# A change to a kernel

A Trainium2 kernel in raw Bass. Each change is traced through the code before it is run; then its result is given, and at the end why.

## The inputs

From the reference program:

~~~python
kernel_name = 'mk_vit_tower_d1_tok_img768_r4_e442e7'
~~~

The reference program's inputs, by name, type and shape:

~~~text
x: float32 [64, 3, 224, 224]
L0_tok_W: float32 [192, 768]
L0_tok_b: float32 [192]
L0_attn_qkv_w: float32 [576, 192]
L0_attn_qkv_b: float32 [576]
L0_attn_ln_g: float32 [192]
L0_attn_ln_b: float32 [192]
L0_ffn_W1: float32 [8, 768, 192]
L0_ffn_b1: float32 [8, 768]
L0_ffn_W2: float32 [8, 192, 768]
L0_ffn_b2: float32 [8, 192]
L0_ffn_Wr1: float32 [192, 192]
L0_ffn_br1: float32 [192]
L0_ffn_Wr2: float32 [8, 192]
L0_ffn_br2: float32 [8]
~~~

## The kernel

This version passes the check below. Parts that the changes do not touch are left out, as marked.

~~~python
from contextlib import ExitStack
import concourse.bass as bass
from concourse import mybir
F32 = mybir.dt.float32
F16 = mybir.dt.float16
BF16 = mybir.dt.bfloat16
U32 = mybir.dt.uint32
I32 = mybir.dt.int32
U16 = mybir.dt.uint16
ALU = mybir.AluOpType
ACT = mybir.ActivationFunctionType
AX = mybir.AxisListType
P = 128
IMAGES = 64
TOKENS = 196
DIM = 192
HI = DIM - P
# ... lines 18 to 24 left out
HALF = TOKENS // 2
# ... lines 26 to 39 left out
BODY_PAIRS = 2
BODY_STEPS = BODY_PAIRS * STEPS
BODIES = PAIRS // BODY_PAIRS
DRAIN = 3
EXPERTS = 8
HIDDEN = 768
FCH = HIDDEN // P
GT = 256
GTILES = GT // P
ROWS_ALL = IMAGES * TOKENS
FGROUPS = ROWS_ALL // GT
T = 512
TJ = T // P
NT = (2 * ROWS_ALL + EXPERTS * (T - 1)) // T
CAP = ROWS_ALL
XROW = 2 * DIM
TAIL = 8
ROW = XROW + 16
# ... lines 58 to 63 stand in the diff
    if not isinstance(value, int) or value > 0:
        eng.wait_ge(sem, value)
class Step:
    def __init__(self, body, kk, ahead):
        k = kk + ahead
        self.s = body * BODY_STEPS + k
        self.pair = body * BODY_PAIRS + k // STEPS
        self.there = not isinstance(body, int) or 0 <= self.s < ALL_STEPS
        self.q = (k // STEPS) % 2
        self.odd = k % 2
        self.group = k % GROUPS
        self.image = (k // GROUPS) % PAIR
        self.first = k % STEPS == 0
        self.before = body + (k // STEPS) // 2
class Pair:
    def __init__(self, body, kk, ahead):
        k = kk // STEPS + ahead
        self.u = body * BODY_PAIRS + k
        self.there = not isinstance(body, int) or 0 <= self.u < PAIRS
        self.q = k % 2
        self.before = body + k // 2
# ... lines 85 to 93 left out
def attention_phase(nc, x_t, w_tok, w_qk_a, w_qk_b, w_v_a, w_v_b, b_tok, b_qk, b_v, ln_cols, row_consts, ident_in,
                    h_dram, att_dram):
    ctx = ExitStack()
    with ctx:
        def sb(name, shape, dt=F32):
            return ctx.enter_context(nc.sbuf_tensor(name, shape, dt))
        def ps(name, shape, dt=F32):
            return ctx.enter_context(nc.psum_tensor(name, shape, dt))
        def sem(name):
            return ctx.enter_context(nc.semaphore(name))
# ... lines 104 to 113 left out
        wqk_bl = sb("wqk_bl", [HI, 2 * GROUPS, P], BF16)
# ... lines 115 to 117 left out
        wv_bl = sb("wv_bl", [HI, DIM], BF16)
# ... lines 119 to 124 left out
        ident = sb("ident", [P, P])
# ... lines 126 to 169 left out
        consts_set = sem("consts_set")
# ... lines 171 to 209 left out
        LOADS = [(wqk_a, w_qk_a), (wqk_b, w_qk_b), (wv_a, w_v_a), (wv_b, w_v_b), (btok, b_tok),
                 (bqk, b_qk), (bv, b_v), (lnc, ln_cols), (rowc, row_consts), (ident, ident_in)]
# ... lines 212 to 217 left out
        CONSTS = 10 + 2 + 8
        block = ctx.enter_context(nc.Block())
        @block.sync
        def _(sp):
            def load_x(pr):
                if pr.there:
                    if not isinstance(pr.u, int) or pr.u >= 2:
                        sp.wait_ge(p_ready[1], patch_uses(pr.u - 2))
                    sp.dma_start(x_buf[pr.q][:], x_t[bass.ds(pr.u, 1)].rearrange("o p c n -> (o p) c n")
# ... lines 227 to 240 left out
            def rows(dram, pr):
                return dram[bass.ds(pr.u, 1)].rearrange("o c p e -> p (o c) e")
# ... lines 243 to 276 left out
        def _(pe):
# ... lines 278 to 301 left out
            def transpose_xn(pr, n):
                if pr.there:
                    if n == 0:
                        pe.wait_ge(xn_ready, pr.u + 1)
                    bank, ready = claim(pr, n)
                    for c in range(TILES):
                        last = nc.tensor.transpose(bank[:, c * HALF:(c + 1) * HALF], xn[:, c, n, :],
                                                   ident[0:HALF, 0:HALF])
                    last.then_inc(ready, 1)
            def project_qk(pr, i):
                if pr.there:
                    if i == 0:
                        pe.wait_ge(x_split, 4 * (pr.u + 1))
                    bank, ready = claim(pr, 2 + i)
                    out = bank[:, 0:COLS]
# ... lines 317 to 320 left out
                    nc.tensor.matmul(out, wqk_bl[:, i, :], x_b[0:HI, :], start=False, stop=True).then_inc(ready, 1)
            def project_v(pr, im, tiles):
# ... lines 323 to 327 left out
                if pr.there:
                    for c in tiles:
# ... lines 330 to 336 left out
                        last = nc.tensor.matmul(out, x_b[0:HI, tokens], wv_bl[:], start=False, stop=True)
                    if c == 1:
                        last.then_inc(p_ready[im], 1)
            def transpose_back(st):
                if st.there:
# ... lines 342 to 344 left out
                    for u in range(2):
                        last = nc.tensor.transpose(m_bank[0:HALF, u * P:(u + 1) * P],
                                                   mixed[st.odd][:, u * HALF:(u + 1) * HALF], ident[:])
                    last.then_inc(back_ready, 1)
# ... lines 349 to 351 left out
            def scores(st, heads):
                if st.there:
# ... lines 354 to 356 left out
                    for hh in heads:
                        head = HG * st.group + hh
                        wait(pe, max_ready, HG * st.s + hh - 1)
                        for u in range(2):
                            last = nc.tensor.matmul(s_bank[hh % 2][0:HALF, u, 0:TOKENS],
# ... lines 362 to 364 left out
                        last.then_inc(s_ready, 1)
            def scores_less_max(st, heads):
                if st.there:
                    if heads[0] == 0:
                        pe.wait_ge(max_rows_ready, st.s + 1)
                    for hh in heads:
                        head = HG * st.group + hh
                        wait(pe, probs_ready, HG * st.s + hh - 1)
                        for v in range(2):
                            out = t_bank[hh % 2][0:HALF, v, 0:TOKENS]
                            last = nc.tensor.matmul(out, k_stack[st.q][:, head, head_cols(st, v)],
                                                    q_stack[st.q][:, head, head_cols(st)], start=True, stop=True)
                        last.then_inc(t_ready, 1)
            def mix(st):
                if st.there:
# ... lines 380 to 383 left out
                    for v in range(2):
                        for hh in range(HG):
                            last = nc.tensor.matmul(o_bank[32 * hh:32 * hh + 32, 0:TOKENS],
                                                    v_buf[st.q][:, 2 * st.image + v, HG * st.group + hh, :],
                                                    probs[st.odd][:, hh, v, :], start=(v == 0), stop=(v == 1))
                    last.then_inc(o_ready, 1)
            def transpose_max(st):
                if st.there:
                    pe.wait_ge(max_parts_ready, st.s + 1)
                    wait(pe, att_ready, st.s - 2)
                    for u in range(2):
                        last = nc.tensor.transpose(max_tr[:, u, 0:HALF], max_parts[st.odd][:, u, :],
                                                   ident16[0:HALF, 0:HALF])
                    last.then_inc(max_tr_ready, 1)
# ... lines 398 to 424 left out
            def fill_pipeline():
                first, second = Pair(0, 0, 0), Pair(0, 0, 1)
                for pr in (first, second):
# ... lines 428 to 430 left out
                    if pr is first:
                        pe.wait_ge(weights_in, 16 * len(LOADS))
                        pe.wait_ge(consts_set, CONSTS)
# ... lines 434 to 457 left out
        def _(dve):
# ... lines 459 to 471 left out
            for i in range(2):
                nc.vector.memset(v_buf[i][:], 0.0).then_inc(consts_set, 1)
                nc.vector.memset(max_parts[i][:], 0.0).then_inc(consts_set, 1)
            nc.vector.memset(padded[:], 0.0).then_inc(consts_set, 1)
            nc.vector.memset(minus_half[:], -0.5).then_inc(consts_set, 1)
            nc.vector.memset(one_eps[:], 1.0 + EPS).then_inc(consts_set, 1)
            nc.vector.memset(eps_sq[:], EPS * EPS).then_inc(consts_set, 1)
            dve.wait_ge(consts_set, 8)
            for i in range(2):
                nc.vector.memset(v_buf[i][:, :, :, HEAD_DIM:HEAD_DIM + 1], 1.0).then_inc(consts_set, 1)
            dve.wait_ge(weights_in, 16 * len(LOADS))
            nc.vector.tensor_scalar(bq_scaled[:], bqk[:, 0:GROUPS], rowc[:, 0:1], None, ALU.mult
                                    ).then_inc(consts_set, 1)
            nc.vector.tensor_copy(ident16[:], ident[:]).then_inc(consts_set, 1)
            parts = ((wqk_a, wqk_ah, wqk_al, P), (wqk_b, wqk_bh, wqk_bl, HI), (wv_a, wv_ah, wv_al, P),
                     (wv_b, wv_bh, wv_bl, HI))
            for whole, high, low, n in parts:
                nc.vector.tensor_copy(high[:], whole[:]).then_inc(consts_set, 1)
            dve.wait_ge(consts_set, CONSTS - 4)
            for whole, high, low, n in parts:
                nc.vector.tensor_tensor(low[:], whole[0:n], high[0:n], ALU.subtract).then_inc(consts_set, 1)
# ... lines 493 to 550 left out
            def split_low(pr):
                if pr.there:
                    dve.wait_ge(x_high, 2 * (pr.u + 1))
                    nc.vector.tensor_tensor(x_al[:], xt_a[:], x_ah[:], ALU.subtract).then_inc(x_split, 2)
                    nc.vector.tensor_tensor(x_b[HI:P, :], xt_b[HI:P, :], x_b[HI:P, :], ALU.subtract
# ... lines 556 to 623 left out
        def _(act):
            def high_patches(pr, tile):
                if pr.there:
# ... lines 627 to 631 left out
                    nc.scalar.copy(x_hi[:, :, cols], x_buf[pr.q][:, :, cols]).then_inc(x_hi_ready, 1)
# ... lines 633 to 635 left out
            for i in range(2):
                for hh in range(HG):
                    nc.scalar.copy(k_stack[i][PARTS:STACK, hh::HG, :],
                                   rowc[PARTS:STACK, 2 + hh:3 + hh].unsqueeze(2).to_broadcast(
                                       [STACK - PARTS, GROUPS, COLS])).then_inc(max_weights_set, 1)
            act.wait_ge(consts_set, CONSTS)
# ... lines 642 to 649 left out
            def copy_mixed(st):
                if st.there:
                    act.wait_ge(o_ready, st.s + 1)
                    wait(act, back_ready, st.s - 1)
                    nc.scalar.copy(mixed[st.odd][:], o_bank[:, 0:TOKENS]).then_inc(mixed_ready, 1)
            def copy_max_rows(st):
                if st.there:
# ... lines 657 to 661 left out
                    nc.scalar.copy(out, max_tr[PARTS:STACK, :, 0:HALF].unsqueeze(1)
# ... lines 663 to 669 left out
            def split_high(pr):
                if pr.there:
                    act.wait_ge(xt_a_ready, pr.u + 1)
                    nc.scalar.copy(x_ah[:], xt_a[:]).then_inc(x_high, 1)
                    act.wait_ge(xt_b_ready, pr.u + 1)
                    nc.scalar.copy(x_b[:], xt_b[:]).then_inc(x_high, 1)
# ... lines 676 to 689 left out
            def take_high(pr, which):
                if pr.there:
# ... lines 692 to 695 left out
                    nc.scalar.copy(qk_hi[:, tiles, :], qk[:, tiles, :]).then_inc(hi_ready, 1)
# ... lines 697 to 741 left out
        def _(pool):
# ... lines 743 to 753 left out
            def layernorm(pr):
                if pr.there:
# ... lines 756 to 761 left out
                    for n, f0, c0, nf in ((0, 0, 0, P), (1, P, 0, HI), (1, P, HI, HI)):
# ... lines 763 to 787 left out
            def step(body, kk):
                k = kk % STEPS
                if kk == -1:
                    first = Pair(0, 0, 0)
                    split_patches(first)
                    pool.wait_ge(consts_set, CONSTS)
# ... lines 794 to 813 left out
def expert_phase(nc, h_dram, att_dram, w1_a, w1_b, w2, b1, wr1_a, wr1_b, br1, wr2_a, wr2_b, br2, b2, expert_ids,
                 ident_in, packed, slots, total_rows, out):
    ctx = ExitStack()
    with ctx:
        def sb(name, shape, dt=F32):
            return ctx.enter_context(nc.sbuf_tensor(name, shape, dt))
        def ps(name, shape, dt=F32):
            return ctx.enter_context(nc.psum_tensor(name, shape, dt))
        def sem(name):
            return ctx.enter_context(nc.semaphore(name))
        stage_a = [sb(f"stage_a{i}", [P, HIDDEN]) for i in range(2)]
        stage_m = [sb(f"stage_m{i}", [P, HIDDEN]) for i in range(2)]
        stage_n = [sb(f"stage_n{i}", [P, HIDDEN]) for i in range(2)]
        stage_2 = [sb(f"stage_2{i}", [P, FCH * DIM]) for i in range(2)]
        pack = [sb(f"pack{i}", [P, PACK], BF16) for i in range(2)]
        b1_rows = sb("b1_rows", [EXPERTS * FCH, P])
        b1_rest = [sb(f"b1_rest{i}", [EXPERTS * FCH, P]) for i in range(2)]
        b1_split = sb("b1_split", [EXPERTS * FCH, 3, P], BF16)
# ... lines 832 to 835 left out
        r1_b = sb("r1_b", [HI, DIM])
        r1_bias = sb("r1_bias", [P, 2])
        r2_a = sb("r2_a", [P, EXPERTS])
        r2_b = sb("r2_b", [HI, EXPERTS])
        r2_bias = sb("r2_bias", [P, GTILES, EXPERTS])
        ids = sb("ids", [P, EXPERTS])
        ident = sb("ident2", [P, P])
# ... lines 843 to 846 left out
        before = sb("before", [P, P], BF16)
# ... lines 848 to 856 left out
        row = [sb(f"row{i}", [P, GTILES, ROW], BF16) for i in range(RING)]
# ... lines 858 to 876 left out
        tiles_i = sb("tiles_i", [P, EXPERTS], I32)
        tiles_s = sb("tiles_s", [P, EXPERTS], I32)
        scan = [sb(f"scan{i}", [P, 4 + EXPERTS]) for i in range(4)]
        tile_no = sb("tile_no", [P, NT])
        row_no = sb("row_no", [P, TJ])
        dummy_no = sb("dummy_no", [P, TJ])
        past = sb("past", [P, NT, EXPERTS])
        past_tiles = sb("past_tiles", [P, NT, EXPERTS])
        expert_f = sb("expert_f", [P, NT])
        start_f = sb("start_f", [P, NT])
        local = sb("local", [P, NT])
        is_expert = sb("is_expert", [P, NT, EXPERTS])
        count_f = sb("count_f", [P, NT])
        wanted = sb("wanted", [P, NT])
        latest = sb("latest", [P, NT])
        offset = sb("offset", [P, NT])
        low_row = sb("low_row", [P, NT])
        high_row = sb("high_row", [P, NT])
        expert_c = sb("expert_c", [P, NT])
        above = sb("above", [P, NT, TJ])
        below = sb("below", [P, NT, TJ])
        blank = sb("blank", [P, TJ * ROW], U16)
        expert_i = sb("expert_i", [P, NT], I32)
        base_i = sb("base_i", [P, NT], I32)
        valid = sb("valid", [P, NT, TJ])
# ... lines 902 to 911 stand in the diff
        dest = [sb(f"dest{i}", [P, TJ], I32) for i in range(2)]
        mh = [sb(f"mh{i}", [P, T], BF16) for i in range(MID)]
        ml = [sb(f"ml{i}", [P, T], BF16) for i in range(MID)]
        y_out = [sb(f"y_out{i}", [P, TJ, DIM]) for i in range(2)]
        bank = [ps(f"bank{i}", [P, 512]) for i in range(8)]
        x_bank = [bank[i].rearrange("p (b n) -> p b n", b=2) for i in range(2)]
        r_bank = [bank[2 + i].rearrange("p (b n) -> p b n", b=2) for i in range(2)]
        score_bank = [bank[4 + i][:, 0:GTILES * EXPERTS].rearrange("p (j e) -> p j e", j=GTILES) for i in range(2)]
# ... lines 920 to 925 stand in the diff
        bias_split = sem("bias_split")
        bias_stored = sem("bias_stored")
        stage_in = [sem(f"stage_in{i}") for i in range(2)]
        w_hi_ready = sem("w_hi_ready")
        w1_lo_ready = sem("w1_lo_ready")
        w2_lo_ready = sem("w2_lo_ready")
        pack_stored = [sem(f"pack_stored{i}") for i in range(2)]
        consts_set = sem("consts_set2")
        masks_set = sem("masks_set")
        rows_in = [sem(f"rows_in{i}") for i in range(2)]
        y_ready = sem("y_ready")
        y_stored = [sem(f"y_stored{i}") for i in range(2)]
        stats_ready = sem("stats_ready2")
        meanvar_ready = sem("meanvar_ready2")
        var_ready = sem("var_ready2")
        rstd_ready = sem("rstd_ready2")
        xn_ready = sem("xn_ready2")
        hi_ready = sem("hi_ready2")
        lo_ready = sem("lo_ready2")
        token_ready = sem("token_ready")
        xt_ps_ready = sem("xt_ps_ready")
        xt_ready = sem("xt_ready")
        r1_ready = sem("r1_ready")
        rh_ready = sem("rh_ready")
        score_ps_ready = sem("score_ps_ready")
        routed = sem("routed")
        expd_ready = sem("expd_ready")
        gates_ready = sem("gates_ready")
        place_ps_ready = sem("place_ps_ready")
        placed = sem("placed")
        blank_set = sem("blank_set")
# ... lines 957 to 966 stand in the diff
        ml_ready = sem("ml_ready")
        used = sem("used")
        evicted = sem("evicted")
        added = sem("added")
# ... lines 971 to 977 stand in the diff
        PLAN = 29
        def groups(*stages):
            return [(g, stage) for g, stage in stages if 0 <= g < FGROUPS]
        def split_at(it):
            return it // 5 if it % 5 == 2 and it // 5 < EXPERTS else None
        block = ctx.enter_context(nc.Block())
        def by_tokens(dram):
            return dram[0:ROWS_ALL].rearrange("(g t) e -> g t e", t=GT)
        def rows(dram, g):
            return dram[g:g + 1].rearrange("o (p j) e -> p (o j) e", p=P)
        @block.sync
        def _(sp):
            def load_rows(g):
                if g < FGROUPS:
                    wait(sp, y_ready, g - 1)
                    sp.dma_start(h_in[g % 2][:], rows(h_dram, g)).then_inc(rows_in[g % 2], 16)
                    sp.dma_start(a_in[g % 2][:], rows(att_dram, g)).then_inc(rows_in[g % 2], 16)
            def store_rows(g):
                sp.wait_ge(y_ready, g + 1)
                sp.dma_start(rows(by_tokens(total_rows), g), y_buf[g % 2][:]).then_inc(y_stored[g % 2], 16)
            def load_expert(e):
# ... lines 999 to 1004 left out
                sp.dma_start(stage_m[i][0:HI], w1_b[0:HI, e]).then_inc(stage_in[i], 16)
                sp.dma_start(stage_m[i][HI:P], w1_a[0:HI, e]).then_inc(stage_in[i], 16)
                sp.dma_start(stage_n[i][0:HI], w1_a[HI:P, e]).then_inc(stage_in[i], 16)
                sp.dma_start(stage_n[i][HI:P], w1_b[HI:P, e]).then_inc(stage_in[i], 16)
                sp.dma_start(stage_2[i][:], w2[:, e].rearrange("p c n -> p (c n)")).then_inc(stage_in[i], 16)
            def store_expert(e):
# ... lines 1011 to 1014 left out
                sp.wait_ge(consts_set, CONSTS)
# ... lines 1016 to 1018 left out
            for e in range(EXPERTS):
                sp.dma_start(slots[e * CAP:e * CAP + T].rearrange("(p j) c -> p (j c)", p=P), blank[:]
# ... lines 1021 to 1027 left out
            load_expert(1)
            for g in range(FGROUPS):
                store_rows(g)
                load_rows(g + 2)
                e = split_at(g - 1)
                if e is not None:
                    store_expert(e)
                    if e + 2 < EXPERTS:
                        load_expert(e + 2)
            sp.wait_ge(pack_stored[0], 16 * EXPERTS // 2)
            sp.wait_ge(pack_stored[1], 16 * EXPERTS // 2)
            sp.wait_ge(bias_split, 10)
            for e in range(EXPERTS):
                sp.dma_start(packed[e, HI:HI + 3, 4 * HIDDEN:5 * HIDDEN].rearrange("r (c f) -> c r f", c=FCH),
                             b1_split[FCH * e:FCH * (e + 1)]).then_inc(bias_stored, 16)
            sp.dma_start(packed[:, 0:3, PACK - DIM:PACK], b2_split[:]).then_inc(bias_stored, 16)
            sp.wait_ge(bias_stored, 16 * (EXPERTS + 1))
            for s in range(RING):
# ... lines 1046 to 1061 stand in the diff
            sp.wait_ge(copied, 16)
        @block.tensor
        def _(pe):
            pe.wait_ge(small_in, 16 * len(SMALL))
            def transpose_x(g):
                q = g % 2
                pe.wait_ge(xn_ready, g + 1)
                wait(pe, xt_ready, g - 1)
                for j in range(GTILES):
                    nc.tensor.transpose(x_bank[q][:, 0, j * P:(j + 1) * P], xn[q][:, j, 0:P], ident[:])
                for j in range(GTILES):
                    last = nc.tensor.transpose(x_bank[q][0:HI, 1, j * P:(j + 1) * P], xn[q][:, j, P:DIM], ident[:])
                last.then_inc(xt_ps_ready, 1)
            def router_hidden(g):
                q = g % 2
                pe.wait_ge(xt_ready, g + 1)
                wait(pe, rh_ready, 2 * (g - 1))
                for b, (f0, nf) in enumerate(((0, P), (P, HI))):
                    nc.tensor.matmul(r_bank[q][0:nf, b, :], r1_a[:, f0:f0 + nf], xt[q][:, 0, :], start=True, stop=False)
                    last = nc.tensor.matmul(r_bank[q][0:nf, b, :], r1_b[:, f0:f0 + nf], xt[q][0:HI, 1, :], start=False,
                                            stop=True)
                last.then_inc(r1_ready, 1)
            def router_scores(g):
# ... lines 1085 to 1087 left out
                for j in range(GTILES):
                    cols = slice(j * P, (j + 1) * P)
                    nc.tensor.matmul(score_bank[q][:, j, :], rh[q][:, 0, cols], r2_a[:], start=True, stop=False)
                    last = nc.tensor.matmul(score_bank[q][:, j, :], rh[q][0:HI, 1, cols], r2_b[:], start=False,
                                            stop=True)
                last.then_inc(score_ps_ready, 1)
            def count(g):
                q = g % 2
                if g == 0:
                    pe.wait_ge(consts_set, CONSTS)
                    pe.wait_ge(masks_set, 1)
                pe.wait_ge(routed, ROUTE * (g + 1))
                wait(pe, placed, PLACE * (g - 2) + 2)
                nc.tensor.matmul(place_bank[q][:, 0, :], before[:], chosen[q][:, 0, :], start=True, stop=True)
                nc.tensor.matmul(place_bank[q][:, 1, :], before[:], chosen[q][:, 1, :], start=True, stop=False)
                nc.tensor.matmul(place_bank[q][:, 1, :], ones[:], chosen[q][:, 0, :], start=False, stop=True)
                nc.tensor.matmul(place_bank[q][:, 2, :], ones[:], chosen[q][:, 0, :], start=True, stop=False)
                nc.tensor.matmul(place_bank[q][:, 2, :], ones[:], chosen[q][:, 1, :], start=False, stop=True
                                 ).then_inc(place_ps_ready, 1)
            for it in range(FGROUPS + 3):
# ... lines 1108 to 1124 stand in the diff
                nc.tensor.matmul(o, w(3), xT[q][:, 0, :], start=False, stop=False)
# ... lines 1126 to 1132 stand in the diff
                high = wst[q][:, 5 * HIDDEN + c * DIM:5 * HIDDEN + (c + 1) * DIM]
                low = wst[q][:, 5 * HIDDEN + (FCH + c) * DIM:5 * HIDDEN + (FCH + c + 1) * DIM]
                for j in range(TJ):
                    cols = slice(j * P, (j + 1) * P)
                    o = y_bank[j // 2][:, j % 2, 0:DIM]
                    nc.tensor.matmul(o, mh[n % MID][:, cols], high, start=(c == 0 and j % 2 == 0), stop=False,
                                     skip_group_check=True)
                    nc.tensor.matmul(o, mh[n % MID][:, cols], low, start=False, stop=False, skip_group_check=True)
                    last = nc.tensor.matmul(o, ml[n % MID][:, cols], high, start=False, stop=False,
                                            skip_group_check=True)
                if c == FCH - 1:
                    for j in range(TJ):
# ... lines 1145 to 1155 stand in the diff
            for s in range(RING):
                nc.vector.memset(row[s][:], 0.0).then_inc(consts_set, 1)
            for i in range(2):
                nc.vector.memset(xe[i][HI:HI + 3, :], 1.0).then_inc(consts_set, 1)
                nc.vector.memset(pack[i][:, 4 * HIDDEN:5 * HIDDEN], 0.0).then_inc(consts_set, 1)
                nc.vector.memset(pack[i][:, PACK - DIM:PACK], 0.0).then_inc(consts_set, 1)
            nc.vector.memset(minus_half[:], -0.5).then_inc(consts_set, 1)
            nc.vector.memset(eps[:], EPS).then_inc(consts_set, 1)
            nc.vector.memset(ones[:], 1.0).then_inc(consts_set, 1)
            nc.vector.memset(three[:], 0.0).then_inc(consts_set, 1)
            for s in range(4):
                nc.vector.memset(scan[s][:, 0:4], 0.0)
            dve.wait_ge(consts_set, 14)
            nc.vector.memset(three[0:3, :], 1.0).then_inc(consts_set, 1)
            def bias_split_op(ins, n):
                ins.then_inc(bias_split, 1)
                dve.wait_ge(bias_split, n)
            dve.wait_ge(b1_in, 16)
            bias_split_op(nc.vector.tensor_copy(b1_split[:, 0], b1_rows[:]), 1)
            bias_split_op(nc.vector.tensor_tensor(b1_rest[0][:], b1_rows[:], b1_split[:, 0], ALU.subtract), 2)
            bias_split_op(nc.vector.tensor_copy(b1_split[:, 1], b1_rest[0][:]), 3)
            bias_split_op(nc.vector.tensor_tensor(b1_rest[1][:], b1_rest[0][:], b1_split[:, 1], ALU.subtract), 4)
            bias_split_op(nc.vector.tensor_copy(b1_split[:, 2], b1_rest[1][:]), 5)
            dve.wait_ge(b2_in, 16)
            bias_split_op(nc.vector.tensor_copy(b2_split[:, 0], b2_rows[:]), 6)
            bias_split_op(nc.vector.tensor_tensor(b2_rest[0][:], b2_rows[:], b2_split[:, 0], ALU.subtract), 7)
            bias_split_op(nc.vector.tensor_copy(b2_split[:, 1], b2_rest[0][:]), 8)
            bias_split_op(nc.vector.tensor_tensor(b2_rest[1][:], b2_rest[0][:], b2_split[:, 1], ALU.subtract), 9)
# ... lines 1184 to 1190 stand in the diff
                i = e % 2
                dve.wait_ge(w_hi_ready, 4 * (e + 1))
                nc.vector.tensor_tensor(pack[i][:, 3 * HIDDEN:4 * HIDDEN], stage_a[i][:], pack[i][:, 0:HIDDEN],
                                        ALU.subtract).then_inc(w1_lo_ready, 1)
                nc.vector.tensor_tensor(pack[i][0:HI, 4 * HIDDEN:5 * HIDDEN], stage_m[i][0:HI],
                                        pack[i][0:HI, HIDDEN:2 * HIDDEN], ALU.subtract).then_inc(w1_lo_ready, 1)
            def statistics(g):
                dve.wait_ge(y_ready, g + 1)
                for j in range(GTILES):
                    nc.vector.bn_stats(stats[:, j, :], y_buf[g % 2][:, j, :]).then_inc(stats_ready, 1)
                dve.wait_ge(stats_ready, GTILES * (g + 1))
                wait(dve, rstd_ready, g)
                nc.vector.memset(spacer[:], 0.0)
                for j in range(GTILES):
                    nc.vector.bn_aggr(meanvar[:, j, :], stats[:, j, :]).then_inc(meanvar_ready, 1)
            def layernorm(g):
                q = g % 2
                dve.wait_ge(rstd_ready, g + 1)
# ... lines 1209 to 1211 left out
                for j in range(GTILES):
                    last = nc.vector.tensor_scalar(xn[q][:, j, :], y_buf[q][:, j, :], meanvar[:, j, 0:1],
                                                   rstd[:, j:j + 1], ALU.subtract, ALU.mult)
                last.then_inc(xn_ready, 1)
            def take_low(g):
                q = g % 2
                dve.wait_ge(hi_ready, g + 1)
                nc.vector.tensor_tensor(row[g % RING][:, :, DIM:XROW], xn[q][:], row[g % RING][:, :, 0:DIM], ALU.subtract
                                        ).then_inc(lo_ready, 1)
            def route(g):
# ... lines 1222 to 1236 left out
                nc.vector.tensor_copy(row[g % RING][:, :, XROW + 2:XROW + 4].bitcast(F32), top_at[:, :, 0:1]
# ... lines 1238 to 1247 left out
            def gates(g):
# ... lines 1249 to 1254 left out
                other = row[g % RING][:, :, XROW + 6:XROW + 8].bitcast(F32).rearrange("p j o -> p (j o)")
                more = row[g % RING][:, :, XROW + 4:XROW + 6].bitcast(F32).rearrange("p j o -> p (j o)")
# ... lines 1257 to 1288 left out
            step(nc.vector.tensor_scalar(tiles_i[:], counts[:], float(T - 1), None, ALU.add))
# ... lines 1290 to 1298 left out
            shape = [P, NT, EXPERTS]
# ... lines 1300 to 1314 left out
            step(nc.vector.tensor_scalar(wanted[:], local[:], float(T), None, ALU.mult))
            step(nc.vector.tensor_scalar(expert_c[:], expert_f[:], float(EXPERTS - 1), None, ALU.min))
            dve.wait_ge(plan, 17)
            step(nc.vector.tensor_scalar(latest[:], count_f[:], float(T), 0.0, ALU.subtract, ALU.max))
# ... lines 1319 to 1325 left out
            dve.wait_ge(plan, 23)
            shape = [P, NT, TJ]
            numbers = row_no[:].unsqueeze(1).to_broadcast(shape)
            step(nc.vector.tensor_tensor(above[:], numbers, low_row[:].unsqueeze(2).to_broadcast(shape), ALU.is_ge))
            step(nc.vector.tensor_tensor(below[:], numbers, high_row[:].unsqueeze(2).to_broadcast(shape), ALU.is_lt))
            dve.wait_ge(plan, 25)
            step(nc.vector.tensor_tensor(valid[:], above[:], below[:], ALU.mult))
            dve.wait_ge(plan, 26)
            step(nc.vector.tensor_scalar(keep[:], valid[:], -1.0, None, ALU.mult))
            step(nc.vector.tensor_scalar(unused[:], valid[:], -1.0, 1.0, ALU.mult, ALU.add))
            dve.wait_ge(plan, 28)
            step(nc.vector.tensor_tensor(instead[:], unused[:], dummy_no[:].unsqueeze(1).to_broadcast(shape),
                                         ALU.mult))
            dve.wait_ge(plan, PLAN)
            def take_low_mid(n):
                dve.wait_ge(mh_ready, n + 1)
                wait(dve, used, n - MID + 1)
                nc.vector.scalar_tensor_tensor(ml[n % MID][:], mid_bank[n % MID][:], 0.0, mh[n % MID][:],
# ... lines 1344 to 1352 stand in the diff
                nc.vector.tensor_tensor(kept[:], token[:, :, 0], keep[:, i, :], ALU.bitwise_and).then_inc(gate_step, 1)
                dve.wait_ge(gate_step, 4 * i + 2)
                nc.vector.tensor_tensor(gate[q][:], gate_m[:], words[:, :, 3], ALU.add).then_inc(gate_step, 1)
                nc.vector.tensor_tensor(dest[q][:], kept[:], instead[:, i, :], ALU.bitwise_or).then_inc(gate_step, 1)
            def evict(i):
                q = i % 2
                dve.wait_ge(used, FCH * (i + 1))
                dve.wait_ge(gate_step, 4 * (i + 1))
                for j in (2, 3):
                    nc.vector.tensor_scalar(y_out[q][:, j, :], y_bank[j // 2][:, j % 2, 0:DIM], gate[q][:, j:j + 1],
                                            None, ALU.mult).then_inc(evicted, 1)
            for n in range(FCH * NT + LAG):
                i, c = n // FCH, n % FCH
                if n < FCH * NT:
                    take_low_mid(n)
                    if c == 3:
                        tile_gates(i)
                if c == LAG - 1 and i > 0:
                    evict(i - 1)
        @block.scalar
        def _(act):
            act.wait_ge(consts_set, CONSTS)
            def split_high(e):
# ... lines 1376 to 1378 left out
                nc.scalar.copy(pack[i][:, 0:HIDDEN], stage_a[i][:]).then_inc(w_hi_ready, 1)
                nc.scalar.copy(pack[i][:, HIDDEN:2 * HIDDEN], stage_m[i][:]).then_inc(w_hi_ready, 1)
                nc.scalar.copy(pack[i][:, 2 * HIDDEN:3 * HIDDEN], stage_n[i][:]).then_inc(w_hi_ready, 1)
                nc.scalar.copy(pack[i][:, 5 * HIDDEN:5 * HIDDEN + FCH * DIM], stage_2[i][:]).then_inc(w_hi_ready, 1)
            def take_high(g):
# ... lines 1384 to 1386 left out
                nc.scalar.copy(row[g % RING][:, :, 0:DIM], xn[q][:]).then_inc(hi_ready, 1)
            def take_xt(g):
# ... lines 1389 to 1391 left out
                nc.scalar.copy(xt[q][:, 0, :], x_bank[q][:, 0, :])
                nc.scalar.copy(xt[q][0:HI, 1, :], x_bank[q][0:HI, 1, :]).then_inc(xt_ready, 1)
            def router_relu(g):
                q = g % 2
                act.wait_ge(r1_ready, g + 1)
                wait(act, score_ps_ready, g - 1)
                for b, nf in enumerate((P, HI)):
                    nc.scalar.activation(rh[q][0:nf, b, :], r_bank[q][0:nf, b, :], ACT.Relu,
                                         bias=r1_bias[0:nf, b:b + 1]).then_inc(rh_ready, 1)
            def exponentials(g):
                q = g % 2
                act.wait_ge(routed, ROUTE * g + 4)
                wait(act, gates_ready, GATES * (g - 1))
                nc.scalar.activation(expd[q][:], gap[q][:], ACT.Exp).then_inc(expd_ready, 1)
            act.wait_ge(small_in, 16 * len(SMALL))
            for it in range(FGROUPS + 3):
                for g, stage in groups((it - 1, exponentials), (it, take_high), (it, take_xt), (it, router_relu)):
                    stage(g)
                e = split_at(it)
                if e is not None:
                    split_high(e)
            act.wait_ge(plan, PLAN)
            def take_high_mid(n):
# ... lines 1415 to 1420 stand in the diff
                act.wait_ge(gate_step, 4 * (i + 1))
                wait(act, added, 16 * TJ * (i - 1))
# ... lines 1423 to 1434 stand in the diff
            nc.gpsimd.affine_select(before[:], ones[:], [[1, P]], ALU.is_gt, 0.0, base=0, channel_multiplier=-1
# ... lines 1436 to 1442 stand in the diff
            pool.wait_ge(consts_set, CONSTS)
            def sum_rows(g):
                q = g % 2
                pool.wait_ge(rows_in[q], 32 * (g // 2 + 1))
                wait(pool, y_stored[q], 16 * (g // 2))
                wait(pool, xn_ready, g - 1)
                nc.gpsimd.tensor_tensor(y_buf[q][:], h_in[q][:], a_in[q][:], ALU.add).then_inc(y_ready, 1)
            def inverse_deviation(g):
                pool.wait_ge(meanvar_ready, GTILES * (g + 1))
                nc.gpsimd.tensor_tensor(var_eps[:], meanvar[:, :, 1], eps[:], ALU.add).then_inc(var_ready, 1)
                pool.wait_ge(var_ready, g + 1)
                wait(pool, xn_ready, g)
                nc.gpsimd.tensor_tensor(rstd[:], var_eps[:], minus_half[:], ALU.pow).then_inc(rstd_ready, 1)
            def number_tokens(g):
                q = g % 2
                wait(pool, sent[g % RING], 64 * (g // RING))
                nc.gpsimd.iota(row[g % RING][:, :, XROW:XROW + 2].bitcast(I32), [[1, GTILES], [0, 1]], base=GT * g,
                               channel_multiplier=GTILES).then_inc(token_ready, 1)
            def send(g):
# ... lines 1462 to 1467 left out
                    pool.wait_ge(blanked, 16 * EXPERTS)
                for j in range(GTILES):
                    for k in range(2):
                        nc.gpsimd.indirect_dma_start(
                            out=slots, out_offset=bass.IndirectOffsetOnAxis(ap=spot[g % RING][:, j, k:k + 1], axis=0),
                            in_=row[g % RING][:, j, :].bitcast(U16), in_offset=None).then_inc(sent[g % RING], 16)
            def split_low(e):
                i = e % 2
                pool.wait_ge(w_hi_ready, 4 * (e + 1))
                nc.gpsimd.tensor_tensor(pack[i][:, 5 * HIDDEN + FCH * DIM:PACK - DIM], stage_2[i][:],
                                        pack[i][:, 5 * HIDDEN:5 * HIDDEN + FCH * DIM], ALU.subtract
                                        ).then_inc(w2_lo_ready, 1)
            sum_rows(0)
            for it in range(FGROUPS + 3):
                for g, stage in groups((it, inverse_deviation), (it + 1, sum_rows), (it, number_tokens),
                                       (it - 2, send)):
                    stage(g)
                e = split_at(it)
# ... lines 1486 to 1496 stand in the diff
                pool.wait_ge(gate_step, 4 * (i + 1))
                if i == 0:
                    pool.wait_ge(y_stored[0], 16 * ((FGROUPS + 1) // 2))
                    pool.wait_ge(y_stored[1], 16 * (FGROUPS // 2))
                wait(pool, added, 16 * TJ * i)
                for j in range(TJ):
                    nc.gpsimd.indirect_dma_start(
                        out=total_rows,
# ... lines 1505 to 1514 stand in the diff
    h_rows = nc.dram_tensor("h_rows", (PAIRS, TILES, HALF, DIM), F32).ap()
    att_rows = nc.dram_tensor("att_rows", (PAIRS, TILES, HALF, DIM), F32).ap()
    packed = nc.dram_tensor("packed", (EXPERTS, P, PACK), BF16).ap()
    slots = nc.dram_tensor("slots", (EXPERTS * CAP, ROW), U16).ap()
    sums = nc.dram_tensor("sums", (ROWS_ALL + T, DIM), F32).ap()
    attention_phase(nc, x_t, w_tok, w_qk_a, w_qk_b, w_v_a, w_v_b, b_tok, b_qk, b_v, ln_cols, row_consts, ident,
                    h_rows, att_rows)
    def by_group(t):
        return t.rearrange("u c p e -> (u c p) e").rearrange("(g t) e -> g t e", t=GT)
    expert_phase(nc, by_group(h_rows), by_group(att_rows), w1_a, w1_b, w2, b1, wr1_a, wr1_b, br1, wr2_a, wr2_b, br2, b2,
                 expert_ids, ident, packed, slots, sums, out)
def layout(x, L0_tok_W, L0_tok_b, L0_attn_qkv_w, L0_attn_qkv_b, L0_attn_ln_g, L0_attn_ln_b, L0_ffn_W1, L0_ffn_b1,
           L0_ffn_W2, L0_ffn_b2, L0_ffn_Wr1, L0_ffn_br1, L0_ffn_Wr2, L0_ffn_br2):
    import numpy as np
    x = np.asarray(x).reshape(IMAGES, 3, 14, 16, 14, 16).transpose(0, 1, 2, 4, 5, 3)
    x = x.reshape(PAIRS, COLS, PCH, P).transpose(0, 3, 2, 1)
    order = np.arange(2 * DIM).reshape(2 * GROUPS, HG, 1, HEAD_DIM)
    order = np.broadcast_to(order, (2 * GROUPS, HG, 2, HEAD_DIM)).reshape(2 * GROUPS, P)
    qkv_w, qkv_b = np.asarray(L0_attn_qkv_w), np.asarray(L0_attn_qkv_b)
    w_qk = qkv_w[order].transpose(2, 0, 1)
    w_v = qkv_w[2 * DIM:].T
# ... lines 1536 to 1544 left out
    w2 = np.asarray(L0_ffn_W2).reshape(EXPERTS, DIM, FCH, P).transpose(3, 0, 2, 1)
    wr1, wr2 = np.asarray(L0_ffn_Wr1).T, np.asarray(L0_ffn_Wr2).T
    br1 = np.asarray(L0_ffn_br1)
    return {
        "x_t": x,
        "w_tok": np.asarray(L0_tok_W).T.reshape(PCH, P, DIM).transpose(1, 0, 2),
# ... lines 1551 to 1553 left out
        "b_qk": qkv_b[order].T,
        "b_v": np.tile(qkv_b[2 * DIM:], (HALF, 1)),
        "ln_cols": ln_cols, "row_consts": row_consts, "ident": np.eye(P, dtype=np.float32),
        "w1_a": w1[:P], "w1_b": np.concatenate([w1[P:], w1[P:]]), "w2": w2,
        "b1": np.asarray(L0_ffn_b1).reshape(EXPERTS * FCH, P),
# ... lines 1559 to 1580 left out
~~~

## The check

Each version is built for the chip and then run in the instruction-level simulator with its race detector on. The run must end, and the outputs must be finite and agree with the reference within bounds. A version can fail by a data race, a semaphore race, a deadlock, NaN or inf, wrong values, a read of memory that it has not written, or a refusal by the build. The simulator fills memory that was never written with NaN and refuses most reads of bytes that still belong to an earlier tile.

## Change 1, to the kernel above

~~~diff
--- before.py
+++ after.py
@@ -58,6 +58,7 @@
 PACK = 5 * HIDDEN + 2 * FCH * DIM + DIM
 RING = 4
 LAG = 2
+DEEP = 3
 MID = 4
 GATE_BLOCKS = 3
 def wait(eng, sem, value):
@@ -902,10 +903,11 @@
         keep = sb("keep", [P, NT, TJ], I32)
         unused = sb("unused", [P, NT, TJ])
         instead = sb("instead", [P, NT, TJ], I32)
-        wst = [sb(f"wst{i}", [P, PACK], BF16) for i in range(2)]
+        wst = [sb(f"wst{i}", [P, PACK], BF16) for i in range(DEEP)]
+        xr = [sb(f"xr{i}", [P, TJ, ROW], BF16) for i in range(DEEP)]
+        ident_b = sb("ident_b", [P, P], BF16)
         xT = [sb(f"xT{i}", [P, 3, T], BF16) for i in range(2)]
         xe = [sb(f"xe{i}", [HI + 3, T], BF16) for i in range(2)]
-        tail = [sb(f"tail{i}", [P, TJ, TAIL], U16) for i in range(2)]
         gate_m = sb("gate_m", [P, TJ])
         gate = [sb(f"gate{i}", [P, TJ]) for i in range(2)]
         kept = sb("kept", [P, TJ], I32)
@@ -920,6 +922,7 @@
         place_bank = [bank[6 + i][:, 0:3 * EXPERTS].rearrange("p (j e) -> p j e", j=3) for i in range(2)]
         mid_bank = bank[0:4]
         y_bank = [bank[4 + i].rearrange("p (j n) -> p j n", j=2) for i in range(2)]
+        tr_bank = [bank[6 + b // 2][:, (b % 2) * 256:(b % 2 + 1) * 256].bitcast(BF16) for b in range(3)]
         small_in = sem("small_in")
         b1_in = sem("b1_in")
         b2_in = sem("b2_in")
@@ -957,10 +960,10 @@
         blanked = sem("blanked")
         sent = [sem(f"sent{i}") for i in range(RING)]
         plan = sem("plan")
-        w_in = [sem(f"w_in{i}") for i in range(2)]
-        xT_in = [sem(f"xT_in{i}") for i in range(2)]
-        tail_in = [sem(f"tail_in{i}") for i in range(2)]
-        xe_ready = sem("xe_ready")
+        w_in = [sem(f"w_in{i}") for i in range(DEEP)]
+        xr_in = [sem(f"xr_in{i}") for i in range(DEEP)]
+        tr_ready = sem("tr_ready")
+        xT_ready = sem("xT_ready")
         gate_step = sem("gate_step")
         mid_ready = sem("mid_ready")
         mh_ready = sem("mh_ready")
@@ -971,7 +974,7 @@
         copied = sem("copied")
         SMALL = [(r1_a, wr1_a), (r1_b, wr1_b), (r1_bias, br1), (r2_a, wr2_a), (r2_b, wr2_b), (r2_bias, br2),
                  (ids, expert_ids), (ident, ident_in)]
-        CONSTS = 17
+        CONSTS = 18
         ROUTE = 10
         GATES = 4
         PLACE = 5
@@ -1046,16 +1049,15 @@
                 sp.wait_ge(sent[s], 64 * ((FGROUPS - s + RING - 1) // RING))
             sp.wait_ge(plan, PLAN)
             for i in range(NT):
-                q = i % 2
+                q = i % DEEP
                 e = sp.value_load(expert_i[0:1, i:i + 1], min_val=0, max_val=EXPERTS - 1)
                 at = sp.value_load(base_i[0:1, i:i + 1], min_val=0, max_val=EXPERTS * CAP - T)
-                wait(sp, used, FCH * (i - 1))
+                wait(sp, used, FCH * (i - DEEP + 1))
                 sp.dma_start(wst[q][:], packed[bass.ds(e, 1)].rearrange("o p n -> p (o n)")).then_inc(w_in[q], 16)
-                wait(sp, xe_ready, i - 1)
-                sp.dma_start_transpose(xT[q][:].bitcast(U16), slots[bass.ds(at, T), 0:XROW]).then_inc(xT_in[q], 16)
-                wait(sp, gate_step, 4 * (i - 1))
-                sp.dma_start(tail[q][:], slots[bass.ds(at, T), XROW:XROW + TAIL].rearrange("(j p) c -> p j c", p=P)
-                             ).then_inc(tail_in[q], 16)
+                wait(sp, tr_ready, 3 * (i - DEEP + 1))
+                wait(sp, gate_step, 4 * (i - DEEP + 1))
+                sp.dma_start(xr[q][:].bitcast(U16), slots[bass.ds(at, T)].rearrange("(p j) c -> p j c", p=P)
+                             ).then_inc(xr_in[q], 16)
             sp.wait_ge(added, 16 * TJ * NT)
             sp.dma_start(out.rearrange("(a b) e -> a (b e)", b=16),
                          total_rows[0:ROWS_ALL].rearrange("(a b) e -> a (b e)", b=16)).then_inc(copied, 16)
@@ -1108,17 +1110,26 @@
                 for g, stage in groups((it - 2, count), (it - 1, router_scores), (it, transpose_x), (it, router_hidden)):
                     stage(g)
             pe.wait_ge(plan, PLAN)
+            def transpose_rows(i, b):
+                if i < NT:
+                    q = i % DEEP
+                    if b == 0:
+                        pe.wait_ge(xr_in[q], 16 * (i // DEEP + 1))
+                    wait(pe, xT_ready, 4 * (i - 1) + (1, 3, 4)[b] if i else 0)
+                    for j in range(TJ):
+                        last = nc.tensor.transpose(tr_bank[b][:, j * P:(j + 1) * P], xr[q][:, j, b * P:(b + 1) * P],
+                                                   ident_b[:])
+                    last.then_inc(tr_ready, 1)
             def hidden(n):
                 i, c = n // FCH, n % FCH
-                q = i % 2
+                q, wq = i % 2, i % DEEP
                 if c == 0:
-                    pe.wait_ge(w_in[q], 16 * (i // 2 + 1))
-                    pe.wait_ge(xT_in[q], 16 * (i // 2 + 1))
-                    pe.wait_ge(xe_ready, i + 1)
+                    pe.wait_ge(w_in[wq], 16 * (i // DEEP + 1))
+                    pe.wait_ge(xT_ready, 4 * (i + 1))
                 wait(pe, ml_ready, n - MID + 1)
                 o = mid_bank[n % MID][:]
                 def w(b, k=P):
-                    return wst[q][0:k, b * HIDDEN + c * P:b * HIDDEN + (c + 1) * P]
+                    return wst[wq][0:k, b * HIDDEN + c * P:b * HIDDEN + (c + 1) * P]
                 nc.tensor.matmul(o, w(0), xT[q][:, 0, :], start=True, stop=False)
                 nc.tensor.matmul(o, w(1), xT[q][:, 1, :], start=False, stop=False)
                 nc.tensor.matmul(o, w(2), xT[q][:, 2, :], start=False, stop=False)
@@ -1126,7 +1137,7 @@
                 nc.tensor.matmul(o, w(4, HI + 3), xe[q][:], start=False, stop=True).then_inc(mid_ready, 1)
             def project(n):
                 i, c = n // FCH, n % FCH
-                q = i % 2
+                q = i % DEEP
                 pe.wait_ge(ml_ready, n + 1)
                 if c == 0:
                     wait(pe, evicted, TJ * i)
@@ -1145,11 +1156,16 @@
                         last = nc.tensor.matmul(y_bank[j // 2][:, j % 2, 0:DIM], three[:], wst[q][:, PACK - DIM:PACK],
                                                 start=False, stop=True, skip_group_check=True)
                 last.then_inc(used, 1)
+            for b in range(3):
+                transpose_rows(0, b)
             for n in range(FCH * NT + LAG):
                 if n < FCH * NT:
                     hidden(n)
                 if n >= LAG:
                     project(n - LAG)
+                i, c = n // FCH, n % FCH
+                if 2 <= c < 5:
+                    transpose_rows(i + 1, c - 2)
         @block.vector
         def _(dve):
             nc.vector.memset(blank[:], 0).then_inc(blank_set, 1)
@@ -1184,7 +1200,8 @@
             bias_split_op(nc.vector.tensor_copy(b2_split[:, 2], b2_rest[1][:]), 10)
             dve.wait_ge(small_in, 16 * len(SMALL))
             nc.vector.tensor_scalar(first_slot[:], ids[:], float(CAP), None, ALU.mult).then_inc(consts_set, 1)
-            dve.wait_ge(consts_set, 16)
+            nc.vector.tensor_copy(ident_b[:], ident[:]).then_inc(consts_set, 1)
+            dve.wait_ge(consts_set, 17)
             nc.vector.tensor_copy(carry[:], first_slot[:]).then_inc(consts_set, 1)
             dve.wait_ge(consts_set, CONSTS)
             def split_low(e):
@@ -1344,9 +1361,9 @@
                                                ALU.max, ALU.subtract).then_inc(ml_ready, 1)
             def tile_gates(i):
                 q = i % 2
-                words = tail[q][:].rearrange("p j c -> p (j c)").bitcast(F32).rearrange("p (j c) -> p j c", j=TJ)
-                token = tail[q][:].rearrange("p j c -> p (j c)").bitcast(I32).rearrange("p (j c) -> p j c", j=TJ)
-                dve.wait_ge(tail_in[q], 16 * (i // 2 + 1))
+                tail = xr[i % DEEP][:, :, XROW:XROW + TAIL]
+                words, token = tail.bitcast(F32), tail.bitcast(I32)
+                dve.wait_ge(xr_in[i % DEEP], 16 * (i // DEEP + 1))
                 wait(dve, added, 16 * TJ * (i - 1))
                 nc.vector.scalar_tensor_tensor(gate_m[:], words[:, :, 1], expert_f[:, i:i + 1], words[:, :, 2],
                                                ALU.is_equal, ALU.mult).then_inc(gate_step, 1)
@@ -1415,6 +1432,15 @@
                 act.wait_ge(mid_ready, n + 1)
                 wait(act, used, n - MID + 1)
                 nc.scalar.activation(mh[n % MID][:], mid_bank[n % MID][:], ACT.Relu).then_inc(mh_ready, 1)
+            def take_rows(i, b):
+                if i < NT:
+                    q = i % 2
+                    act.wait_ge(tr_ready, 3 * i + b + 1)
+                    if b == 0:
+                        wait(act, mid_ready, FCH * (i - 1))
+                    nc.scalar.copy(xT[q][:, b, :], tr_bank[b]).then_inc(xT_ready, 1)
+                    if b == 1:
+                        nc.scalar.copy(xe[q][0:HI, :], tr_bank[b][0:HI]).then_inc(xT_ready, 1)
             def evict(i):
                 q = i % 2
                 act.wait_ge(used, FCH * (i + 1))
@@ -1423,12 +1449,16 @@
                 for j in (0, 1):
                     nc.scalar.mul(y_out[q][:, j, :], y_bank[j // 2][:, j % 2, 0:DIM], gate[q][:, j:j + 1]
                                   ).then_inc(evicted, 1)
+            for b in range(3):
+                take_rows(0, b)
             for n in range(FCH * NT + LAG):
                 i, c = n // FCH, n % FCH
                 if n < FCH * NT:
                     take_high_mid(n)
                 if c == LAG - 1 and i > 0:
                     evict(i - 1)
+                if c >= 3:
+                    take_rows(i + 1, c - 3)
         @block.gpsimd
         def _(pool):
             pool.wait_ge(consts_set, 14)
@@ -1436,7 +1466,7 @@
                                     ).then_inc(masks_set, 1)
             nc.gpsimd.iota(tile_no[:], [[1, NT]], base=0, channel_multiplier=0,
                            allow_small_or_imprecise_dtypes=True).then_inc(masks_set, 1)
-            nc.gpsimd.iota(row_no[:], [[P, TJ]], base=0, channel_multiplier=1,
+            nc.gpsimd.iota(row_no[:], [[1, TJ]], base=0, channel_multiplier=TJ,
                            allow_small_or_imprecise_dtypes=True).then_inc(masks_set, 1)
             nc.gpsimd.iota(dummy_no[:], [[P, TJ]], base=ROWS_ALL, channel_multiplier=1,
                            allow_small_or_imprecise_dtypes=True).then_inc(masks_set, 1)
@@ -1486,11 +1516,6 @@
                 if e is not None:
                     split_low(e)
             nc.gpsimd.memset(spacer[:], 0.0).then_inc(masks_set, 1)
-            def copy_edge(i):
-                q = i % 2
-                pool.wait_ge(xT_in[q], 16 * (i // 2 + 1))
-                wait(pool, used, FCH * (i - 1))
-                nc.gpsimd.tensor_copy(xe[q][0:HI, :], xT[q][0:HI, 1, :]).then_inc(xe_ready, 1)
             def add_rows(i):
                 q = i % 2
                 pool.wait_ge(evicted, TJ * (i + 1))
@@ -1505,10 +1530,7 @@
                         out_offset=bass.IndirectOffsetOnAxis(ap=dest[q][:, j:j + 1].bitcast(U32), axis=0),
                         in_=y_out[q][:, j, :], in_offset=None, compute_op=ALU.add).then_inc(added, 16)
             pool.wait_ge(plan, PLAN)
-            copy_edge(0)
             for i in range(NT):
-                if i + 1 < NT:
-                    copy_edge(i + 1)
                 add_rows(i)
 def build(nc, x_t, w_tok, w_qk_a, w_qk_b, w_v_a, w_v_b, b_tok, b_qk, b_v, ln_cols, row_consts, ident, w1_a, w1_b, w2, b1,
           wr1_a, wr1_b, br1, wr2_a, wr2_b, br2, b2, expert_ids, out):
~~~

### Trace

1. The hunks in order.
- `DEEP = 3` is added.
- `wst` grows from 2 to 3 copies. `xr` (3 × [P,4,400] BF16) and `ident_b` are added, and `tail` is removed.
- `tr_bank` adds three BF16 views on banks 6 and 7.
- Semaphores: `w_in` and `xr_in` have 3 copies, `tr_ready` and `xT_ready` are added, and `xT_in`, `tail_in` and `xe_ready` go. `CONSTS` becomes 18.
- SP: the transposing DMA and the tail DMA become one plain load into `xr`.
- PE: `transpose_rows` is added, `hidden` and `project` are reindexed, and three calls are made up front plus one at each c = 2, 3, 4.
- DVE: `ident_b` is written and `tile_gates` reads `xr`.
- ACT: `take_rows` fills `xT` and `xe`.
- Pool: `row_no` is renumbered and `copy_edge` is removed.

2. Space. Growth is 12672 (`wst`) + 9600 (`xr`) + 256 − 128 = 22400 bytes per partition. The full total cannot be formed because declarations are left out. The large printed buffers, with plausible sizes for the hidden ones, come to roughly 172 KB against about 208 KiB. No shortage shows.

3. Constants. DVE increments are 4 (`row`) + 2 + 2 + 2 + 4 = 14, then `three` 15, `first_slot` 16, `ident_b` 17, `carry` 18. The wait `dve.wait_ge(consts_set, 17)` precedes `carry`, and `CONSTS` is 18. PE waits for CONSTS in `count(0)`, so `ident_b` is written before any row transpose. The count is consistent.

4. Row order. The load is `"(p j) c -> p j c"`, so xr[p,j] is slot row 4p+j. Transposing block j puts it in column 128j+p, and `project` places that column at partition p of `y_bank` part j. Gate and token come from xr[p,j]. `row_no` is now base 0, step 1 over j, multiplier 4, giving 4p+j. For p=5, j=2 all give row 22. `dummy_no` keeps its own 512 distinct values. Feature blocks 0:128, 128:256 and 256:384 cover XROW = 384, and block 1's first 64 partitions are the high features that `xe` needs. The `xe` ones rows 64:67 are untouched. Values agree.

5. Operand legality. The transposes are BF16 in and BF16 out. The Trainium skill, PSUM page, says a transpose writes the input dtype uncast and that 2-byte pairs land correctly for aligned unit-step even runs: here 128 elements from offsets 256j bytes. ACT reads BF16 from PSUM, which is allowed. The tail view begins at byte 768 of an 800-byte row, both multiples of 4, and bitcasts to [P,4,4], so indices up to 3 are in bounds. Columns 392:400 of a row are covered by `row` memset or by the blank.

6. Slot reuse on SP. For i=3, q=0: `wait(sp, used, 6)` means tile 0 is fully projected; `tr_ready` ≥ 3 means tile 0 is transposed; `gate_step` ≥ 4 means its four gate steps are complete. For i=55 the values are 318, 159 and 212, closing tile 52. Each slot has its own semaphore, and its next load follows consumption of the former one, so no increment of a later load can satisfy an earlier wait.

7. Could PE and ACT deadlock? PE emits b=0,1,2 of tile i+1 at c=2,3,4 of tile i. ACT takes them at c=3,4,5. ACT for tile 1, b=0 needs tr_ready ≥ 4, given at PE c=2. `hidden(6)` needs xT_ready ≥ 8, given after ACT's c=5. At tile 55 the `i < NT` guard stops both, and n=336, 337 have c=0, 1. No cycle appears.

8. `xT` and `xe` reuse. `take_rows(i,0)` waits for mid_ready ≥ 6(i−1). For i=2 that is 6, so all of tile 0's hidden matmuls have finished reading xT[0] and xe[0]; b=1 and b=2 follow on ACT's queue. The removed Pool waits protected only the same buffers. This closes.

9. Banks. `bank[6 + b // 2][:, (b % 2) * 256:...]` gives b=0: bank 6 bytes 0..1023; b=1: bank 6 bytes 1024..2047; b=2: bank 7 bytes 0..1023. `place_bank` used 6 and 7 earlier, but `plan` ≥ 29 comes after its last use. Blocks 0 and 1 therefore share one bank over all 128 partitions. Is PE's write of b=1 ordered with ACT's read of b=0?

10. First trip. PE runs `transpose_rows(0, b)` for b=0,1,2 with `wait(pe, xT_ready, ... if i else 0)`. The value is 0, so `wait` issues nothing. After b=0, `tr_ready` is 1 and PE continues directly into four transposes to bank 6's upper half. ACT has `act.wait_ge(tr_ready, 3 * i + b + 1)` = 1 and then copies `tr_bank[0]`, bank 6's lower half, over 512 columns. Neither instruction waits for the other. The byte ranges are disjoint but the bank and quadrants are the same.

11. Middle trip, i+1 = 2. b=1 is issued at c=3 of tile 1 and waits for xT_ready ≥ 4·1+3 = 7. Tile 1's copies had already reached 8 before `hidden(6)`, so this wait is already met. The value that would show tile 2's b=0 copy complete is 9. The intervening `project(n-2)` waits for `ml_ready` of an earlier chunk and says nothing about ACT's `take_rows(2,0)`, issued at the same c=3. The pair is again unordered. By contrast b=0 of tile 2 is safe, since `hidden` waited for all four increments. Block 2 is in bank 7 and does not meet the reads of bank 6.

12. Does disjointness of columns excuse it? The Trainium skill, PSUM page, states that a TensorE write and a ScalarE read on the same bank × quadrant at once collide even at disjoint columns, and that guarding must be by bank and quadrant, not by address. The evictions use bank 4 on ACT and bank 5 on DVE, each after `used`, and `project` waits for `evicted` before the next tile's writes, so they add no such pair.

13. Weighing. Arithmetic, row order, counts and slot reuse hold. The only fault found is the unordered PE write of `tr_bank[1]` against the ACT read of `tr_bank[0]` in bank 6. It is open from the first tile, where nothing separates them, and recurs on each tile. The forecast is a PSUM bank conflict, reported as a data race. The remaining doubt is whether the detector reports conflicts at disjoint columns.

Verdict before the run: it fails with a data race (chance of passing: 17 in 100).

### Result

The version failed with a data race.

~~~text
PsumBankConflict: PSUM bank conflict (core 0): Activation READ(bank6) and the earlier PE WRITE(bank6) both use PSUM bank 6, partitions 0-31, and nothing orders them: the earlier instruction is PE instruction #10377 and engine Activation is only synchronized with PE instructions through #10373.
Prior Instruction I-8787 :  PE Matmult out=[dt.bfloat16@bank6_set+896:[[1024, 128], [1, 128]]] in=[dt.bfloat16@ident_b_set:[[128, 128], [1, 128]], dt.bfloat16@xr0_set+1328:[[1600, 128], [1, 128]]] start_tensor_calc=True stop_tensor_calc=True is_transpose=True tile_size=(128, 128) tile_position=(0, 0)  update:S[tr_ready]++1
Current Instruction I-21586 : ACT TensorCopy wait:S[tr_ready]>=1 out=[dt.bfloat16@xT0_set:[[1536, 128], [1, 512]]] in=[dt.bfloat16@bank6_set:[[1024, 128], [1, 512]]]  update:S[xT_ready]++1
~~~

## Trying a fix

Steps 9 to 11 found it: `tr_bank[0]` and `tr_bank[1]` share bank 6. PE #10377 is the last transpose of b=1 (offset 896); Activation's copy is synchronized only through #10373, the last of b=0. Pairing b=0 with b=2 leaves one block between them, and b=2 then waits for b=0's copy.

~~~diff
--- before.py
+++ after.py
@@ -923,5 +923,5 @@
         mid_bank = bank[0:4]
         y_bank = [bank[4 + i].rearrange("p (j n) -> p j n", j=2) for i in range(2)]
-        tr_bank = [bank[6 + b // 2][:, (b % 2) * 256:(b % 2 + 1) * 256].bitcast(BF16) for b in range(3)]
+        tr_bank = [bank[6 + b % 2][:, (b // 2) * 256:(b // 2 + 1) * 256].bitcast(BF16) for b in range(3)]
         small_in = sem("small_in")
         b1_in = sem("b1_in")
@@ -1116,5 +1116,5 @@
                     if b == 0:
                         pe.wait_ge(xr_in[q], 16 * (i // DEEP + 1))
-                    wait(pe, xT_ready, 4 * (i - 1) + (1, 3, 4)[b] if i else 0)
+                    wait(pe, xT_ready, 4 * i + (0, -1, 1)[b])
                     for j in range(TJ):
                         last = nc.tensor.transpose(tr_bank[b][:, j * P:(j + 1) * P], xr[q][:, j, b * P:(b + 1) * P],
~~~

Block 2 now waits for 4i+1, after the copy of block 0; block 0 waits for 4i, after the previous block 2; block 1 has bank 7 alone. For i=0 the values are 0, -1 and 1, so only block 2 waits. The copy it needs comes at c=3 on ACT, after `hidden` of that chunk, so no cycle appears. Counts and space are unchanged. A second fault hidden behind the first remains the main doubt. Chance of passing: 86 in 100.

The patched version passed the check.

The pass confirms that the two hunks together cure the fault in the simulator; neither ran alone, and the patched version was not run on a chip. The patch gives up the overlap of block 2's transposes with ACT's copy of block 0 of the same tile. For tile 0 the copy that block 2 needs is that of `take_rows(0, 0)`, which ACT issues before its loop; only for later tiles does it come at c=3.

## Why change 1 failed

The deciding rule is in the message and the Trainium skill's PSUM page: two engines on one bank × quadrant must be ordered even at disjoint columns. Before the change no row block passed through PSUM: the transposing DMA filled `xT` directly, so this pair of accesses did not exist. That page measured `PSUM_COLLISION` and wrong reads for such overlap, so a run on a chip can end with that error and wrong data when the two coincide; this kernel's chip timing was not run.

The trace in hindsight. Step 10 decided it, and it holds. The message settles step 13's doubt whether the detector reports conflicts at disjoint columns. Step 11's recurrence on later tiles follows from the code (the wait is for 7, already at 8, where 9 is needed), but the failing run stopped at the first tile. Step 2's total of "roughly 172 KB" guessed at hidden buffers; its growth of 22400 bytes recounts correctly. Step 9's claim that `plan` follows the last use of `place_bank` rested on left-out lines; the patched version, which still uses banks 6 and 7, passed.

To carry over. When a change places views in PSUM, map each view to its physical bank and 32-partition quadrants, and check that any two accesses by different engines to one bank × quadrant are ordered, reads and disjoint columns included.
